# A change to a kernel

A Trainium2 kernel in Tile for eight cores. Each change is traced through the code before it is run; then its result is given, and at the end why.

## The inputs

From the reference program:

~~~python
kernel_name = 'mk_recurrent_d1_jaxref_r4_177763'
_drawn_inputs = setup_float32
def setup_float32(seed: int=0):
    np.random.seed(seed)
    _w = jnp.asarray
    def _L0_attn_setup():
        import jax, jax.numpy as jnp
        import numpy as np
        D_INNER = 512
        D_STATE = 16
        DT_RANK = 128
        BATCH = 2
        SEQLEN = 512
        key = jax.random.key(0)
        ks = jax.random.split(key, 5)
        x = jax.random.normal(ks[0], (BATCH, SEQLEN, D_INNER), dtype=jnp.float32)
        x_proj_w = jax.random.normal(ks[1], (DT_RANK + 2 * D_STATE, D_INNER), dtype=jnp.float32) * (1.0 / np.sqrt(D_INNER))
        dt_proj_w = jax.random.normal(ks[2], (D_INNER, DT_RANK), dtype=jnp.float32) * (1.0 / np.sqrt(DT_RANK))
        dt_proj_b = jax.random.normal(ks[3], (D_INNER,), dtype=jnp.float32) * 0.1
        a_init = jnp.broadcast_to(jnp.arange(1, D_STATE + 1, dtype=jnp.float32)[None, :], (D_INNER, D_STATE))
        A_log = jnp.log(a_init)
        D_param = jnp.ones((D_INNER,), dtype=jnp.float32)
        return {'x': x, 'x_proj_w': x_proj_w, 'dt_proj_w': dt_proj_w, 'dt_proj_b': dt_proj_b, 'A_log': A_log, 'D_param': D_param}
    _L0_attn_in = _L0_attn_setup()
    def _L0_ffn_setup():
        import jax, jax.numpy as jnp
        import numpy as np
        N, S, D = (8, 512, 512)
        O = 512
        E = 8
        K = 2
        key = jax.random.key(0)
        ks = jax.random.split(key, 5)
        scale_in = 1.0 / np.sqrt(D)
        x = jax.random.normal(ks[0], (N, S, D), dtype=jnp.float32)
        gate_w = jax.random.uniform(ks[1], (D, E), dtype=jnp.float32, minval=-scale_in, maxval=scale_in)
        gate_b = jax.random.uniform(ks[2], (E,), dtype=jnp.float32, minval=-scale_in, maxval=scale_in)
        expert_w = jax.random.uniform(ks[3], (E, D, O), dtype=jnp.float32, minval=-scale_in, maxval=scale_in)
        expert_b = jax.random.uniform(ks[4], (E, O), dtype=jnp.float32, minval=-scale_in, maxval=scale_in)
        return {'x': x, 'gate_w': gate_w, 'gate_b': gate_b, 'expert_w': expert_w, 'expert_b': expert_b}
    _L0_ffn_in = _L0_ffn_setup()
    _d = {'L0_attn_x': _L0_attn_in['x'], 'L0_attn_x_proj_w': _L0_attn_in['x_proj_w'], 'L0_attn_dt_proj_w': _L0_attn_in['dt_proj_w'], 'L0_attn_dt_proj_b': _L0_attn_in['dt_proj_b'], 'L0_attn_A_log': _L0_attn_in['A_log'], 'L0_attn_D_param': _L0_attn_in['D_param'], 'L0_ffn_gate_w': _L0_ffn_in['gate_w'], 'L0_ffn_gate_b': _L0_ffn_in['gate_b'], 'L0_ffn_expert_w': _L0_ffn_in['expert_w'], 'L0_ffn_expert_b': _L0_ffn_in['expert_b']}
    _x0 = _d['L0_attn_x']
    _d['L0_attn_x'] = jax.random.normal(jax.random.fold_in(jax.random.key(0), 1), (16, 512, 512), dtype=_x0.dtype)
    del _x0
    return _d
def setup_float32(seed=0):
    import zlib
    import numpy as np
    out = dict(_drawn_inputs(seed))
    spreads = {'L0_attn_D_param': (1.0, 0.2)}
    factors = {}
    for name, (base, spread) in spreads.items():
        noise = np.random.default_rng([zlib.crc32(name.encode()), seed]).standard_normal(out[name].shape)
        drawn = base * np.exp(spread * noise) if base else spread * noise
        out[name] = jnp.asarray(drawn.astype(out[name].dtype))
    for name, factor in factors.items():
        out[name] = (out[name] * factor).astype(out[name].dtype)
    return out
def setup_inputs():
    return {k: jnp.asarray(v).astype(jnp.bfloat16) for k, v in setup_float32(0).items()}
~~~

## The kernel

This version passes the check below.

~~~python
from concourse import mybir, bass
from concourse.masks import make_identity
dt = mybir.dt
ALU = mybir.AluOpType
AF = mybir.ActivationFunctionType
AX = mybir.AxisListType
BF = dt.bfloat16
F32 = dt.float32
EPS = 1e-5
NT = 23
def input_shard_spec():
    return {"L0_attn_x": (("core_a", "core_b", "hbm"), None, None)}
def kernel(tc, ins, outs):
    nc = tc.nc
    x = ins["L0_attn_x"]
    out = outs[0]
    groups = [list(range(8))]
    cm = tc.tile_pool(name="cst", bufs=1)
    cst = cm.__enter__()
    cw = tc.tile_pool(name="wrk", bufs=3)
    wrk = cw.__enter__()
    ce_ = tc.tile_pool(name="early", bufs=1)
    early = ce_.__enter__()
    cp = tc.tile_pool(name="ps", bufs=1, space=bass.MemoryType.PSUM)
    ps = cp.__enter__()
    cd = tc.tile_pool(name="dram", bufs=1, space=bass.MemoryType.DRAM)
    dram = cd.__enter__()
    UNITS = [(0, 1, 0, 2), (1, 1, 0, 2), (2, 2, 0, 1), (2, 2, 1, 1)]
    xs = early.tile([128, 8, 512], BF, name="xs")
    xv = x.rearrange("b (kt p par) d -> par b p kt d", par=2, p=128)
    wxp = early.tile([128, 512], BF, name="wxp")
    wxb = early.tile([32, 512], BF, name="wxb")
    wdt = early.tile([128, 4, 128], BF, name="wdt")
    alog = early.tile([128, 4, 16], BF, name="alog")
    bdt_row = early.tile([1, 512], BF, name="bdt_row")
    dpar_row = early.tile([1, 512], BF, name="dpar_row")
    gw = early.tile([128, 4, 8], BF, name="gw")
    gb_row = early.tile([1, 8], BF, name="gb_row")
    nc.sync.dma_start(out=xs[:, 0:2, :], in_=xv[0, 0])
    nc.scalar.dma_start(out=xs[:, 2:4, :], in_=xv[0, 1])
    nc.sync.dma_start(out=xs[:, 4:6, :], in_=xv[1, 0])
    nc.scalar.dma_start(out=xs[:, 6:8, :], in_=xv[1, 1])
    nc.sync.dma_start(out=gw[:], in_=ins["L0_ffn_gate_w"].rearrange("(c p) e -> p c e", p=128))
    nc.sync.dma_start(out=wxp[:], in_=ins["L0_attn_x_proj_w"][0:128, :])
    nc.sync.dma_start(out=wxb[:], in_=ins["L0_attn_x_proj_w"][128:160, :])
    nc.sync.dma_start(out=wdt[:], in_=ins["L0_attn_dt_proj_w"].rearrange("(c p) r -> p c r", p=128))
    nc.sync.dma_start(out=bdt_row[:], in_=ins["L0_attn_dt_proj_b"][:].unsqueeze(0))
    nc.sync.dma_start(out=gb_row[:], in_=ins["L0_ffn_gate_b"][:].unsqueeze(0))
    nc.sync.dma_start(out=dpar_row[:], in_=ins["L0_attn_D_param"][:].unsqueeze(0))
    nc.sync.dma_start(out=alog[:], in_=ins["L0_attn_A_log"].rearrange("(c p) n -> p c n", p=128))
    ident = cst.tile([128, 128], BF, name="ident")
    make_identity(nc, ident[:])
    ones = cst.tile([128, 128], BF, name="ones")
    nc.vector.memset(ones[:], 1.0)
    mhalf = cst.tile([128, 8], F32, name="mhalf")
    nc.vector.memset(mhalf[:], -0.5)
    zeros = early.tile([128, 512], BF, name="zeros")
    nc.vector.memset(zeros[:], 0.0)
    xsl = dram.tile([NT * 128, 512], BF, name="xsl")
    ysl = dram.tile([NT * 128, 512], BF, name="ysl")
    def zfill(i0, i1):
        nc.sync.dma_start(out=xsl[i0 * 128:i1 * 128, :].rearrange("(i p) d -> p i d", p=128),
                          in_=zeros[:].unsqueeze(1).broadcast_to([128, i1 - i0, 512]))
    zfill(0, NT)
    dcat = cst.tile([128, 4, 3, 512], BF, name="dcat")
    nc.vector.memset(dcat[:, :, 2, :].rearrange("p c (b k) -> p c b k", b=2)[:, :, :, 0:1], 1e30)
    duo = cst.tile([128, 4, 2, 258], BF, name="duo")
    nc.vector.memset(duo[:, :, :, 0:1], 0.0)
    tri = early.tile([128, 128], BF, name="tri")
    nc.gpsimd.affine_select(out=tri[:], in_=ones[:], compare_op=ALU.is_gt, fill=0.0, base=0, pattern=[[1, 128]], channel_multiplier=-1)
    iota8 = early.tile([128, 8], F32, name="iota8")
    nc.gpsimd.iota(iota8[:], pattern=[[1, 8]], base=0, channel_multiplier=0, allow_small_or_imprecise_dtypes=True)
    iotaT = early.tile([128, NT], F32, name="iotaT")
    nc.gpsimd.iota(iotaT[:], pattern=[[1, NT]], base=0, channel_multiplier=0, allow_small_or_imprecise_dtypes=True)
    iotaP = early.tile([128, 1], F32, name="iotaP")
    nc.gpsimd.iota(iotaP[:], pattern=[[0, 1]], base=0, channel_multiplier=1, allow_small_or_imprecise_dtypes=True)
    am = cst.tile([128, 4, 16], F32, name="am")
    pg = ps.tile([128, 8, 8], F32, name="pg", tag="y", bufs=1)
    xTs = {}
    wxpT = early.tile([128, 4, 160], BF, name="wxpT")
    wdtT = early.tile([128, 512], BF, name="wdtT")
    mv = early.tile([128, 8, 2], F32, name="mv")
    stt = early.tile([128, 8, 6], F32, name="stt")
    rstd = early.tile([128, 8], F32, name="rstd")
    nmr = early.tile([128, 8], F32, name="nmr")
    xn = cst.tile([128, 8, 512], BF, name="xn")
    xnT = cst.tile([128, 4, 1024], BF, name="xnT")
    dtT = early.tile([128, 1024], BF, name="dtT")
    bcT = early.tile([32, 1024], BF, name="bcT")
    scr = dram.tile([32, 1024], BF, name="scr")
    cols = cst.tile([128, 24], F32, name="cols")
    be = cst.tile([128, 16, 512], BF, name="be")
    ce = cst.tile([128, 16, 512], BF, name="ce")
    co = cst.tile([128, 16, 512], BF, name="co")
    bct = cst.tile([128, 8, 32], F32, name="bct")
    dut = cst.tile([128, 8, 512], BF, name="dut")
    diagB = cst.tile([128, 4, 16, 128], BF, name="diagB")
    diagD = cst.tile([128, 4, 128], BF, name="diagD")
    diagS = cst.tile([128, 4, 128], BF, name="diagS")
    k2 = lambda ap: ap.rearrange("p (b k) -> p b k", b=2)
    ACP = nc.scalar.copy
    VCP = nc.vector.tensor_copy
    def gate_tr(t, eng):
        pt = ps.tile([128, 4, 128], BF, name="ptx", tag="m", bufs=3)
        for c in range(4):
            nc.tensor.transpose(pt[:, c, :], xs[:, t, c * 128:(c + 1) * 128], ident[:])
        xT = early.tile([128, 4, 128], BF, name="xT", bufs=3)
        eng(xT[:], pt[:])
        xTs[t] = xT
    def gate_mm(t):
        for c in range(4):
            nc.tensor.matmul(pg[:, t, :], xTs[t][:, c, :], gw[:, c, :], start=(t == 0 and c == 0), stop=(t == 7 and c == 3))
    def keep_warm(n):
        pw = ps.tile([128, 512], F32, name="pw", tag="u", bufs=3)
        for i in range(n):
            nc.tensor.matmul(pw[:], ones[:], zeros[:], start=True, stop=True)
    def tr_wxp():
        pt = ps.tile([128, 4, 160], BF, name="ptw", tag="m", bufs=3)
        for c in range(4):
            nc.tensor.transpose(pt[:, c, 0:128], wxp[:, c * 128:(c + 1) * 128], ident[:])
            nc.tensor.transpose(pt[:, c, 128:160], wxb[:, c * 128:(c + 1) * 128], ident[0:32, 0:32])
        ACP(wxpT[:], pt[:])
    def tr_wdt():
        pt = ps.tile([128, 512], BF, name="ptd", tag="m", bufs=3)
        for c in range(4):
            nc.tensor.transpose(pt[:, c * 128:(c + 1) * 128], wdt[:, c, :], ident[:])
        ACP(wdtT[:], pt[:])
    def pcol():
        pc = ps.tile([128, 512], F32, name="pcol", tag="m", bufs=3)
        for c in range(4):
            nc.tensor.matmul(pc[:, c:c + 1], bdt_row[0:1, c * 128:(c + 1) * 128], ones[0:1, 0:1], start=(c == 0), stop=False)
        for c in range(4):
            nc.tensor.matmul(pc[:, 4 + c:5 + c], dpar_row[0:1, c * 128:(c + 1) * 128], ones[0:1, 0:1], start=False, stop=False)
        for c in range(4):
            nc.tensor.matmul(pc[:, 8:16], ones[:], gw[:, c, :], start=False, stop=False)
        nc.tensor.matmul(pc[:, 16:24], ones[0:1, :], gb_row[:], start=False, stop=True)
        ACP(cols[:], pc[:, 0:24])
    def stat_a(h0):
        sl = slice(h0, h0 + 4)
        nc.vector.tensor_scalar(rstd[:, sl], mv[:, sl, 1], EPS, None, ALU.add)
        nc.gpsimd.tensor_tensor(rstd[:, sl], rstd[:, sl], mhalf[:, sl], ALU.pow)
    def stat_b(h0):
        sl = slice(h0, h0 + 4)
        nc.vector.scalar_tensor_tensor(nmr[:, sl], mv[:, sl, 0], -1.0, rstd[:, sl], ALU.mult, ALU.mult)
    def norm(t):
        nc.vector.tensor_scalar(xn[:, t, :], xs[:, t, :], rstd[:, t:t + 1], nmr[:, t:t + 1], ALU.mult, ALU.add)
    def xn_tr(t, eng):
        pt = ps.tile([128, 4, 128], BF, name="ptx", tag="m", bufs=3)
        for c in range(4):
            nc.tensor.transpose(pt[:, c, :], xn[:, t, c * 128:(c + 1) * 128], ident[:])
        eng(xnT[:, :, t * 128:(t + 1) * 128], pt[:])
    def proj_dt(par, eng):
        sl = slice(par * 512, par * 512 + 512)
        pm = ps.tile([128, 512], F32, name="pdt", tag="u", bufs=3)
        for c in range(4):
            nc.tensor.matmul(pm[:], wxpT[:, c, 0:128], xnT[:, c, sl], start=(c == 0), stop=(c == 3))
        eng(dtT[:, sl], pm[:])
    def proj_bc(par, eng):
        sl = slice(par * 512, par * 512 + 512)
        pm = ps.tile([128, 512], F32, name="pbc", tag="u", bufs=3)
        for c in range(4):
            nc.tensor.matmul(pm[0:32, :], wxpT[:, c, 128:160], xnT[:, c, sl], start=(c == 0), stop=(c == 3))
        eng(bcT[:, sl], pm[0:32, :])
        nc.sync.dma_start(out=scr[:, sl], in_=bcT[:, sl])
    def bcast(n0, n1):
        nsl = slice(n0, n1)
        nc.sync.dma_start(out=be[:, nsl, :], in_=scr[n0:n1, 511:1023].partition_broadcast(128))
        nc.sync.dma_start(out=co[:, nsl, :], in_=scr[16 + n0:16 + n1, 512:1024].partition_broadcast(128))
        nc.sync.dma_start(out=ce[:, nsl, :], in_=scr[16 + n0:16 + n1, 0:512].partition_broadcast(128))
    def tr_bc():
        pb = ps.tile([128, 8, 32], BF, name="pbct", tag="m", bufs=3)
        for t in range(8):
            nc.tensor.transpose(pb[:, t, :], bcT[:, t * 128:(t + 1) * 128], ident[0:32, 0:32])
        VCP(bct[:], pb[:])
    def soft(c):
        for par in range(2):
            pm = ps.tile([128, 512], F32, name="pdl", tag="u", bufs=3)
            nc.tensor.matmul(pm[:], wdtT[:, c * 128:(c + 1) * 128], dtT[:, par * 512:par * 512 + 512], start=True, stop=True)
            nc.scalar.activation(dcat[:, c, par, :], pm[:], AF.Softplus, bias=cols[:, c:c + 1])
    dues = {}
    def prep_a(c):
        nc.vector.tensor_tensor(k2(dcat[:, c, 2, :])[:, :, 1:256], k2(dcat[:, c, 0, :])[:, :, 1:256],
                                k2(dcat[:, c, 1, :])[:, :, 0:255], ALU.add)
        due = wrk.tile([128, 512], BF, name="due", bufs=1)
        dues[c] = due
        nc.vector.tensor_tensor(due[:], dcat[:, c, 0, :], xnT[:, c, 0:512], ALU.mult)
        nc.vector.tensor_tensor(duo[:, c, :, 1:257], k2(dcat[:, c, 1, :]), k2(xnT[:, c, 512:1024]), ALU.mult)
    def prep_b(c, eng):
        pt = ps.tile([128, 4, 128], BF, name="ptu", tag="m", bufs=3)
        for k in range(4):
            nc.tensor.transpose(pt[:, k, :], dues[c][:, k * 128:(k + 1) * 128], ident[:])
        eng(dut[:, 0:4, c * 128:(c + 1) * 128], pt[:])
    def prep_odd(c, eng):
        pt = ps.tile([128, 4, 128], BF, name="ptu", tag="m", bufs=3)
        for k in range(4):
            nc.tensor.transpose(pt[:, k, :], duo[:, c, k // 2, 1 + (k % 2) * 128:129 + (k % 2) * 128], ident[:])
        eng(dut[:, 4:8, c * 128:(c + 1) * 128], pt[:])
    def mk_diag(q, nv):
        for i in range(8):
            n, k = q * 2 + i // 4, i % 4
            if i >= nv:
                nc.scalar.activation(diagB[:, k, n, :], ident[:], AF.Copy, scale=bct[:, k, n:n + 1])
            else:
                nc.vector.tensor_scalar(diagB[:, k, n, :], ident[:], bct[:, k, n:n + 1], None, ALU.mult)
    GRP = [(u, q) for u in range(4) for q in range(8)]
    NG = len(GRP)
    st8 = [dict() for _ in range(NG)]
    yt = {}
    def blk(u, i):
        c0, ncn, b0, nb = UNITS[u]
        if ncn == 1:
            return i, c0, i
        return b0 * 2 + i % 2, c0 + i // 2, (i % 2) * 2 + i // 2
    def bc4(u, a, nsl):
        c0, ncn, b0, nb = UNITS[u]
        v = a[:, nsl, :].rearrange("p n (b k) -> p n b k", b=2)
        if ncn == 2:
            v = v[:, :, b0:b0 + 1, :].broadcast_to([128, 2, 2, 256])
        return v
    f4 = lambda ap: ap.rearrange("p n (b k) -> p n b k", b=2)
    def exps(i, js=(0, 1)):
        u, q = GRP[i]
        c0, ncn, b0, nb = UNITS[u]
        if 0 in js:
            st8[i]["E"] = wrk.tile([128, 3, 2, 512], BF, name="E")
        E = st8[i]["E"]
        for j in js:
            n = q * 2 + j
            if ncn == 1:
                ii = [nc.scalar.activation(E[:, :, j, :], dcat[:, c0, :, :], AF.Exp, scale=am[:, c0, n:n + 1])]
            else:
                ii = [nc.scalar.activation(E[:, :, j, s * 256:(s + 1) * 256], dcat[:, c0 + s, :, b0 * 256:(b0 + 1) * 256],
                                           AF.Exp, scale=am[:, c0 + s, n:n + 1]) for s in range(2)]
    def mulG(i):
        u, q = GRP[i]
        G = wrk.tile([128, 2, 512], BF, name="G")
        st8[i]["G"] = G
        nc.gpsimd.tensor_tensor(f4(G[:]), bc4(u, co, slice(q * 2, q * 2 + 2)), f4(st8[i]["E"][:, 1]), ALU.mult)
    def mulTa(i):
        u, q = GRP[i]
        c0, ncn, b0, nb = UNITS[u]
        t1 = wrk.tile([128, 2, 512], BF, name="t1", bufs=2)
        st8[i]["t1"] = t1
        if ncn == 1:
            du = duo[:, c0, :, 0:256]
        else:
            du = duo[:, c0:c0 + 2, b0, 0:256]
        nc.vector.tensor_tensor(f4(t1[:]), bc4(u, be, slice(q * 2, q * 2 + 2)), du.unsqueeze(1).broadcast_to([128, 2, 2, 256]), ALU.mult)
    def mulTb(i):
        t1 = st8[i]["t1"]
        nc.vector.tensor_tensor(t1[:], t1[:], st8[i]["E"][:, 0], ALU.mult)
    def udiag(i, j):
        u, q = GRP[i]
        up = ps.tile([128, 512], F32, name="u", tag="u", bufs=3)
        st8[i]["u", j] = up
        for m in range(4):
            k, c, _ = blk(u, m)
            nc.tensor.matmul(up[:, m * 128:(m + 1) * 128], dut[:, k, c * 128:(c + 1) * 128], diagB[:, k, q * 2 + j, :],
                             start=(m == 0), stop=False)
    def uident(i, j):
        nc.tensor.matmul(st8[i]["u", j][:], ident[:], st8[i]["t1"][:, j, :], start=False, stop=True)
    def scan(i, j):
        if j == 0:
            st8[i]["h"] = wrk.tile([128, 2, 512], BF, name="h", bufs=2)
        nc.vector.tensor_tensor_scan(st8[i]["h"][:, j, :], st8[i]["E"][:, 2, j, :], st8[i]["u", j][:], 0.0, ALU.mult, ALU.add)
    def mulPe(i):
        nc.vector.tensor_tensor(st8[i]["G"][:], st8[i]["G"][:], st8[i]["h"][:], ALU.mult)
    def mulPo(i):
        u, q = GRP[i]
        po = wrk.tile([128, 2, 512], BF, name="po")
        st8[i]["po"] = po
        eng = nc.vector if i in DVE_PO else nc.gpsimd
        eng.tensor_tensor(f4(po[:]), bc4(u, ce, slice(q * 2, q * 2 + 2)), f4(st8[i]["h"][:]), ALU.mult)
    def start_y(u):
        y = ps.tile([128, 8, 128], F32, name="y", tag="y", bufs=1)
        yt[u] = y
        for par in range(2):
            for m in range(4):
                k, c, o = blk(u, m)
                t = par * 4 + k
                nc.tensor.matmul(y[:, par * 4 + o, :], xnT[:, c, t * 128:(t + 1) * 128], diagD[:, c, :], start=(m == 0), stop=False)
        for m in range(4):
            k, c, o = blk(u, m)
            nc.tensor.matmul(y[:, 4 + o, :], diagS[:, k, :], dut[:, 4 + k, c * 128:(c + 1) * 128], start=False, stop=False)
    def yacc(i):
        u, q = GRP[i]
        if q == 0:
            start_y(u)
        y = yt[u]
        for j in range(2):
            for par in range(2):
                src = st8[i]["G"] if par else st8[i]["po"]
                for m in range(4):
                    _, _, o = blk(u, m)
                    nc.tensor.matmul(y[:, par * 4 + o, :], src[:, j, m * 128:(m + 1) * 128], ident[:], start=False,
                                     stop=(q == 7 and j == 1 and m == 3))
    lg = early.tile([128, 8, 8], F32, name="lg")
    lt = early.tile([128, 8, 8], F32, name="lt")
    B88 = [128, 8, 8]
    bt = lambda ap: ap.unsqueeze(1).broadcast_to(B88)
    be_ = lambda ap: ap.unsqueeze(2).broadcast_to(B88)
    mx = early.tile([128, 8, 8], F32, name="mx")
    ix = early.tile([128, 8, 8], dt.uint32, name="ix")
    ixf = early.tile([128, 2, 8], F32, name="ixf")
    oh = early.tile([128, 2, 8, 8], F32, name="oh")
    sel = early.tile([128, 9, 8], BF, name="sel")
    nc.vector.memset(sel[:, 8, :], 0.0)
    o8 = early.tile([128, 8], F32, name="o8")
    nc.vector.memset(o8[:], 1.0)
    pr = ps.tile([128, 9, 8], F32, name="pr", tag="m", bufs=3)
    ci = early.tile([128, 2, 8], dt.int32, name="ci")
    ntl = early.tile([128, 8], F32, name="ntl")
    incl = early.tile([128, 8], F32, name="incl")
    sb8 = early.tile([128, 8], F32, name="sb8")
    S = early.tile([128, 8, 8], F32, name="S")
    slot = cst.tile([128, 2, 8], dt.int32, name="slot")
    sk = early.tile([128, 2, 8, 8], F32, name="sk")
    sf = early.tile([128, 2, 8], F32, name="sf")
    ge = early.tile([8, NT, 8], F32, name="ge")
    ef = early.tile([8, NT], F32, name="ef")
    eid = cst.tile([1, NT], dt.int32, name="eid")
    ohT = cst.tile([8, NT], BF, name="ohT")
    bcp = early.tile([128, 4, 16], F32, name="bcp")
    bcs = early.tile([128, 4], F32, name="bcs")
    def route_a():
        nc.vector.tensor_tensor(lg[:], pg[:], be_(rstd[:]), ALU.mult)
        nc.vector.tensor_tensor(lt[:], bt(cols[:, 8:16]), be_(nmr[:]), ALU.mult)
        nc.vector.tensor_tensor(lt[:], lt[:], bt(cols[:, 16:24]), ALU.add)
        nc.vector.tensor_tensor(lg[:], lg[:], lt[:], ALU.add)
        for t in range(8):
            nc.vector.max(mx[:, t, :], lg[:, t, :])
        for t in range(8):
            nc.vector.max_index(ix[:, t, :], mx[:, t, :], lg[:, t, :])
        nc.vector.tensor_copy(ixf[:], ix[:, :, 0:2].rearrange("p t k -> p k t"))
        for k in range(2):
            nc.vector.tensor_tensor(oh[:, k], bt(iota8[:]), be_(ixf[:, k, :]), ALU.is_equal)
        nc.vector.tensor_tensor(sel[:, 0:8], oh[:, 0], oh[:, 1], ALU.add)
    def route_pe():
        nc.tensor.matmul(pr[:], tri[:], sel[:], start=True, stop=False)
        for t in range(8):
            nc.tensor.matmul(pr[:, t + 1:9, :], ones[:], sel[:, t:t + 1, :].broadcast_to([128, 8 - t, 8]), start=False, stop=(t == 7))
    def route_b():
        V = nc.vector
        V.tensor_scalar(ci[:, 0], pr[:, 8, :], 127.0, None, ALU.add)
        V.tensor_scalar(diagD[:, 0, :], ident[:], cols[:, 4:5], None, ALU.mult)
        V.tensor_scalar(ci[:, 1], ci[:, 0], 7, None, ALU.logical_shift_right)
        V.tensor_scalar(diagD[:, 1, :], ident[:], cols[:, 5:6], None, ALU.mult)
        V.tensor_copy(ntl[:], ci[:, 1])
        V.tensor_scalar(diagD[:, 2, :], ident[:], cols[:, 6:7], None, ALU.mult)
        V.tensor_tensor_scan(incl[:], o8[:], ntl[:], 0.0, ALU.mult, ALU.add)
        V.tensor_scalar(diagD[:, 3, :], ident[:], cols[:, 7:8], None, ALU.mult)
        V.tensor_tensor(sb8[:], incl[:], ntl[:], ALU.subtract)
        V.tensor_tensor(bcp[:], bct[:, 4:8, 0:16], bct[:, 4:8, 16:32], ALU.mult)
        V.scalar_tensor_tensor(S[:], bt(sb8[:]), 128.0, pr[:, 0:8, :], ALU.mult, ALU.add)
        V.reduce_sum(bcs[:], bcp[:], axis=AX.X)
        for k in range(2):
            V.tensor_tensor(sk[:, k], S[:], oh[:, k], ALU.mult)
        V.tensor_scalar(diagS[:, 0, :], ident[:], bcs[:, 0:1], None, ALU.mult)
        for k in range(2):
            V.reduce_sum(sf[:, k], sk[:, k], axis=AX.X)
        V.tensor_scalar(diagS[:, 1, :], ident[:], bcs[:, 1:2], None, ALU.mult)
        V.tensor_copy(slot[:], sf[:])
    def route_c():
        V = nc.vector
        V.tensor_tensor(ge[:], iotaT[0:8, :].unsqueeze(2).broadcast_to([8, NT, 8]), incl[0:8, :].unsqueeze(1).broadcast_to([8, NT, 8]), ALU.is_ge)
        V.tensor_scalar(diagS[:, 2, :], ident[:], bcs[:, 2:3], None, ALU.mult)
        V.reduce_sum(ef[:], ge[:], axis=AX.X)
        V.tensor_scalar(diagS[:, 3, :], ident[:], bcs[:, 3:4], None, ALU.mult)
        V.tensor_scalar(ef[:], ef[:], 7.0, None, ALU.min)
        V.tensor_copy(eid[:], ef[0:1, :])
        V.tensor_scalar(ohT[:], ef[:], iotaP[0:8, 0:1], None, ALU.is_equal)
    ms = tc.manual_schedule()
    ms.__enter__()
    warm = early.tile([128, 1], BF, name="warm")
    nc.scalar.activation(warm[:], ones[:, 0:1], AF.Exp)
    keep_warm(4)
    for t in range(4):
        gate_tr(t, ACP)
        keep_warm(1)
        if t > 0:
            gate_mm(t - 1)
    tr_wxp()
    gate_mm(3)
    gate_tr(4, ACP)
    keep_warm(2)
    tr_wdt()
    gate_mm(4)
    keep_warm(3)
    nc.scalar.activation(am[:], alog[:], AF.Exp)
    for t in range(8):
        nc.vector.bn_stats(stt[:, t, :], xs[:, t, :])
        if t > 0:
            nc.vector.bn_aggr(mv[:, t - 1, :], stt[:, t - 1, :])
        if t == 4:
            stat_a(0)
    stat_b(0)
    nc.vector.bn_aggr(mv[:, 7, :], stt[:, 7, :])
    norm(0)
    stat_a(4)
    for t in range(1, 4):
        norm(t)
    for t in range(4):
        xn_tr(t, ACP)
    pcol()
    stat_b(4)
    for t in range(4, 8):
        norm(t)
    xn_tr(4, VCP)
    xn_tr(5, ACP)
    xn_tr(6, VCP)
    xn_tr(7, ACP)
    nc.scalar.activation(warm[:], ones[:, 0:1], AF.Softplus)
    proj_dt(0, ACP)
    proj_bc(0, VCP)
    proj_dt(1, ACP)
    proj_bc(1, VCP)
    bcast(0, 2)
    bcast(2, 4)
    for q in range(1, 4):
        bcast(q * 4, q * 4 + 4)
    for t in range(5, 8):
        gate_tr(t, VCP)
        if t == 6:
            soft(0)
        if t > 5:
            gate_mm(t - 1)
    tr_bc()
    gate_mm(7)
    soft(1)
    route_a()
    nc.vector.tensor_scalar(am[:], am[:], -1.0, None, ALU.mult)
    prep_a(0)
    soft(2)
    route_pe()
    soft(3)
    prep_b(0, VCP)
    route_b()
    mk_diag(0, 8)
    mulTa(0)
    exps(0)
    udiag(0, 0)
    udiag(0, 1)
    route_c()
    def scatter(t):
        for k in range(2):
            ii = nc.gpsimd.indirect_dma_start(out=xsl[:, :], out_offset=bass.IndirectOffsetOnAxis(ap=slot[:, k, t:t + 1], axis=0),
                                              in_=xn[:, t, :], in_offset=None)
            tc.declare_no_dep(ii.ins, group="scatter", reason="the slots of all tokens are distinct")
            tc.add_to_no_dep_group("scatter", ii.ins)
    ce_.__exit__(None, None, None)
    cl = tc.tile_pool(name="late", bufs=1)
    late = cl.__enter__()
    wex = late.tile([128, 8, 4, 512], BF, name="wex")
    web = cst.tile([8, 512], BF, name="web")
    def load_wex(e):
        nc.sync.dma_start(out=wex[:, e], in_=ins["L0_ffn_expert_w"][e].rearrange("(c p) o -> p c o", p=128))
    nc.sync.dma_start(out=web[:], in_=ins["L0_ffn_expert_b"][:, :])
    xgs = {}
    def load_xg(i):
        xg = wrk.tile([128, 2, 512], BF, name="xg", bufs=4)
        i1 = min(NT, i + 2)
        nc.sync.dma_start(out=xg[:, 0:i1 - i, :], in_=xsl[i * 128:i1 * 128, :].rearrange("(i p) d -> p i d", p=128))
        xgs[i] = xgs[i + 1] = xg
    moe = {}
    def moe_a(i):
        xg = xgs[i]
        pt = ps.tile([128, 4, 128], BF, name="ptg", tag="m", bufs=3)
        for c in range(4):
            nc.tensor.transpose(pt[:, c, :], xg[:, i % 2, c * 128:(c + 1) * 128], ident[:])
        xgT = wrk.tile([128, 4, 128], BF, name="xgT", bufs=2)
        moe[i] = xgT
        nc.scalar.copy(xgT[:], pt[:])
    def moe_b(i):
        e = nc.tensor.value_load(eid[0:1, i:i + 1], min_val=0, max_val=7)
        z = ps.tile([128, 512], F32, name="z", tag="m", bufs=3)
        nc.tensor.matmul(z[:], ohT[:, i:i + 1].broadcast_to([8, 128]), web[:], start=True, stop=False)
        for c in range(4):
            nc.tensor.matmul(z[:], moe[i][:, c, :], wex[:, bass.ds(e, 1), c, :], start=False, stop=(c == 3))
        moe[i] = z
    def moe_c(i):
        r = wrk.tile([128, 512], BF, name="r", bufs=2)
        nc.scalar.activation(r[:], moe[i][:], AF.Relu)
        nc.sync.dma_start(out=ysl[i * 128:(i + 1) * 128, :], in_=r[:])
    yks = {}
    def gather(t):
        yk = wrk.tile([128, 2, 512], BF, name="yk", tag="xg", bufs=4)
        yks[t] = yk
        for k in range(2):
            nc.gpsimd.indirect_dma_start(out=yk[:, k], out_offset=None, in_=ysl[:, :],
                                         in_offset=bass.IndirectOffsetOnAxis(ap=slot[:, k, t:t + 1], axis=0))
    g = xn
    def combine_a(t):
        yk = yks[t]
        nc.vector.tensor_tensor(yk[:, 0], yk[:, 0], yk[:, 1], ALU.add)
        nc.scalar.activation(yk[:, 1], yk[:, 0], AF.Tanh, scale=0.25)
    def combine_b(t):
        yk = yks[t]
        nc.vector.scalar_tensor_tensor(g[:, t, :], yk[:, 1], 1.0, yk[:, 0], ALU.add, ALU.mult)
    ysb = cst.tile([128, 8, 256], BF, name="ysb")
    def evac_y(u):
        nc.scalar.activation(ysb[:, :, u * 128:(u + 1) * 128], yt[u][:], AF.Copy, scale=0.25)
    net = {}
    def open_net(sems):
        if "ev" not in net:
            cl.__exit__(None, None, None)
            net["pool"] = tc.tile_pool(name="late2", bufs=1)
            lp = net["pool"].__enter__()
            net["ev"] = [lp.tile([128, 8, 1024], BF, name=f"every{i}") for i in range(2)]
        else:
            net["cm"].__exit__(None, None, None)
        net["cm"] = tc.collective(replica_groups=groups, shared_outs=[e[:] for e in net["ev"]], sems=sems)
        net["cc"] = net["cm"].__enter__()
    ov = out.rearrange("(r b) (kt p par) d -> r par b p kt d", r=8, par=2, p=128)
    def bcast_out(i, ev, piece):
        cc = net["cc"]
        inc = cc.remote_dma_broadcast_einops(ev, piece.rearrange("p t d -> p (t d)"), remote_sem=cc.sems[i],
                                             repeat="R p f -> S p R f")
        cc.wait_inc(cc.sems[i], inc, acquire=[ev])
    def send01():
        csl = slice(0, 256)
        for par in range(2):
            bcast_out(par, net["ev"][par][:], ysb[:, par * 4:par * 4 + 4, :])
        for par in range(2):
            for r in range(8):
                nc.sync.dma_start(out=ov[r, par, :, :, :, csl].rearrange("b p kt d -> p (b kt) d"),
                                  in_=net["ev"][par][:, r, :].rearrange("p (k d) -> p k d", d=256))
    def send_b(b, piece):
        csl = slice(256, 512)
        ev = net["ev"][b]
        if b == 0:
            bcast_out(0, ev[:], piece)
        else:
            for par in range(2):
                bcast_out(1 + par, ev[:, :, par * 512:par * 512 + 512], piece[:, par * 2:par * 2 + 2, :])
        for par in range(2):
            for r in range(8):
                eng = nc.scalar if b == 1 and r % 2 else nc.sync
                eng.dma_start(out=ov[r, par, b, :, :, csl],
                              in_=ev[:, r, par * 512:par * 512 + 512].rearrange("p (k d) -> p k d", d=256))
    xrs = {}
    xvo = x.rearrange("b (kt p par) d -> par p b kt d", par=2, p=128)
    def load_x(key, csl, bsl):
        nb = bsl.stop - bsl.start
        w = csl.stop - csl.start
        xr = wrk.tile([128, 4 * nb, w], BF, name=f"xr{key}", bufs=1)
        xrs[key] = xr
        for par in range(2):
            for b in range(nb):
                o = par * 2 * nb + b * 2
                nc.sync.dma_start(out=xr[:, o:o + 2, :], in_=xvo[par, :, bsl.start + b, :, csl])
    def finish01():
        csl = slice(0, 256)
        xr = xrs[0]
        nc.vector.tensor_tensor(ysb[:], ysb[:], g[:, :, csl], ALU.mult)
        nc.vector.tensor_tensor(ysb[:], ysb[:], xr[:], ALU.add)
        send01()
    pre_x = {}
    pieces = {}
    def evac_b():
        piece = wrk.tile([128, 4, 256], BF, name="piece", bufs=1)
        pieces[2] = piece
        nc.scalar.activation(piece[:], yt[2][:].rearrange("p (t s) d -> p t (s d)", s=2), AF.Copy, scale=0.25)
    def finish_b(u):
        b0 = UNITS[u][2]
        csl = slice(256, 512)
        xr = xrs[1 + b0]
        if u == 2:
            piece = pieces[2][:]
        else:
            piece = wrk.tile([128, 2, 512], BF, name="pc3", tag="xg", bufs=4)[:].rearrange("p t (k d) -> p (t k) d", d=256)
        y4 = yt[u][:].rearrange("p (t s) d -> p t (s d)", s=2)
        for par in range(2):
            s = slice(par * 2, par * 2 + 2)
            t0 = par * 4 + b0 * 2
            if u == 2:
                nc.vector.tensor_tensor(piece[:, s, :], piece[:, s, :], g[:, t0:t0 + 2, csl], ALU.mult)
            else:
                nc.vector.scalar_tensor_tensor(piece[:, s, :], y4[:, s, :], 0.25, g[:, t0:t0 + 2, csl], ALU.mult, ALU.mult)
        nc.vector.tensor_tensor(piece, piece, xr[:], ALU.add)
        send_b(b0, piece)
    hooks = {i: [] for i in range(NG)}
    hookA = {i: [] for i in range(NG)}
    hookB = {i: [] for i in range(NG)}
    for i in range(4):
        hooks[i] += [lambda e=i: load_wex(2 * e), lambda e=i: load_wex(2 * e + 1)]
    for i in range(6):
        hooks[i].append(lambda q=i + 2: mk_diag(q, 3))
    hooks[0].append(lambda: prep_odd(0, ACP))
    for t in range(3, 8):
        hooks[(t - 3) // 2].append(lambda t=t: scatter(t))
    for c in range(1, 4):
        hooks[4 * c].append(lambda c=c: prep_a(c))
        hookA[4 * c + 1].append(lambda c=c: prep_b(c, ACP))
        hookA[4 * c + 2].append(lambda c=c: prep_odd(c, ACP))
    hooks[2].append(lambda: load_xg(0))
    for i in range(NT):
        it = 3 + i // 2 if i < 6 else 6 + int((i - 6) / 1.65)
        if i % 2 == 0 and i + 2 < NT:
            hooks[it].append(lambda i=i: load_xg(i + 2))
        hookA[it].append(lambda i=i: moe_a(i))
        hookB[it + 1].append(lambda i=i: moe_b(i))
        hookA[it + 1].insert(0, lambda i=i: moe_c(i))
    hooks[13] += [lambda: load_x(0, slice(0, 256), slice(0, 2)), lambda: load_x(1, slice(256, 512), slice(0, 1)),
                  lambda: load_x(2, slice(256, 512), slice(1, 2))]
    for t in range(8):
        hooks[17 + t // 2].append(lambda t=t: gather(t))
        hooks[18 + t // 2].append(lambda t=t: combine_a(t))
        hookB[20 + t // 2].append(lambda t=t: combine_b(t))
    hooks[18].append(lambda: open_net(2))
    hooks[23].append(finish01)
    hooks[28].append(lambda: open_net(3))
    hooks[28].append(lambda: finish_b(2))
    DVE_PO = {0, 1, 2, 17, 18, 19, 20}
    mulTb(0)
    uident(0, 0)
    uident(0, 1)
    scatter(0)
    mulTa(1)
    exps(1)
    scatter(1)
    mulG(0)
    scatter(2)
    mk_diag(1, 4)
    for i in range(NG):
        nx = i + 1 < NG
        scan(i, 0)
        if nx:
            mulG(i + 1)
            udiag(i + 1, 0)
            mulTb(i + 1)
        for f in hookB[i]:
            f()
        scan(i, 1)
        if i + 2 < NG:
            mulTa(i + 2)
            exps(i + 2)
        mulPe(i)
        mulPo(i)
        if i > 0:
            yacc(i - 1)
            if GRP[i - 1] in ((0, 7), (1, 7)):
                evac_y(GRP[i - 1][0])
            if GRP[i - 1] == (2, 7):
                evac_b()
        if nx:
            uident(i + 1, 0)
            udiag(i + 1, 1)
            uident(i + 1, 1)
        for f in hookA[i]:
            f()
        for f in hooks[i]:
            f()
    yacc(NG - 1)
    finish_b(3)
    ms.__exit__(None, None, None)
    net["cm"].__exit__(None, None, None)
    for m in (cd, cp, net["pool"], cw, cm):
        m.__exit__(None, None, None)
~~~

## The check

Each version is built for the chip and then run in the instruction-level simulator with its race detector on. The run must end, and the outputs must be finite and agree with the reference within bounds. A version can fail by a data race, a semaphore race, a deadlock, NaN or inf, wrong values, a read of memory that it has not written, or a refusal by the build. The simulator fills memory that was never written with NaN and refuses most reads of bytes that still belong to an earlier tile. Tile gives a tile its slot at its first write; tiles of one tag take their slots in the order in which the code first writes them, while other ready work may be reordered; a deadlock over slots is found when the kernel is built.

## Change 1, to the kernel above

~~~diff
--- before.py
+++ after.py
@@ -416,8 +416,6 @@
     proj_bc(1, VCP)
     bcast(0, 2)
     bcast(2, 4)
-    for q in range(1, 4):
-        bcast(q * 4, q * 4 + 4)
     for t in range(5, 8):
         gate_tr(t, VCP)
         if t == 6:
@@ -581,8 +579,11 @@
     hooks = {i: [] for i in range(NG)}
     hookA = {i: [] for i in range(NG)}
     hookB = {i: [] for i in range(NG)}
-    for i in range(4):
-        hooks[i] += [lambda e=i: load_wex(2 * e), lambda e=i: load_wex(2 * e + 1)]
+    bcast(4, 8)
+    hooks[1].append(lambda: bcast(8, 12))
+    hooks[3].append(lambda: bcast(12, 16))
+    for e in range(8):
+        hooks[1 + e // 3].append(lambda e=e: load_wex(e))
     for i in range(6):
         hooks[i].append(lambda q=i + 2: mk_diag(q, 3))
     hooks[0].append(lambda: prep_odd(0, ACP))
@@ -592,9 +593,9 @@
         hooks[4 * c].append(lambda c=c: prep_a(c))
         hookA[4 * c + 1].append(lambda c=c: prep_b(c, ACP))
         hookA[4 * c + 2].append(lambda c=c: prep_odd(c, ACP))
-    hooks[2].append(lambda: load_xg(0))
+    hooks[3].append(lambda: load_xg(0))
     for i in range(NT):
-        it = 3 + i // 2 if i < 6 else 6 + int((i - 6) / 1.65)
+        it = 5 + int(i / 1.8)
         if i % 2 == 0 and i + 2 < NT:
             hooks[it].append(lambda i=i: load_xg(i + 2))
         hookA[it].append(lambda i=i: moe_a(i))
@@ -603,14 +604,14 @@
     hooks[13] += [lambda: load_x(0, slice(0, 256), slice(0, 2)), lambda: load_x(1, slice(256, 512), slice(0, 1)),
                   lambda: load_x(2, slice(256, 512), slice(1, 2))]
     for t in range(8):
-        hooks[17 + t // 2].append(lambda t=t: gather(t))
-        hooks[18 + t // 2].append(lambda t=t: combine_a(t))
-        hookB[20 + t // 2].append(lambda t=t: combine_b(t))
-    hooks[18].append(lambda: open_net(2))
-    hooks[23].append(finish01)
-    hooks[28].append(lambda: open_net(3))
-    hooks[28].append(lambda: finish_b(2))
-    DVE_PO = {0, 1, 2, 17, 18, 19, 20}
+        hooks[19 + t // 2].append(lambda t=t: gather(t))
+        hooks[20 + t // 2].append(lambda t=t: combine_a(t))
+        hookB[22 + t // 2].append(lambda t=t: combine_b(t))
+    hooks[19].append(lambda: open_net(2))
+    hooks[25].append(finish01)
+    hooks[29].append(lambda: open_net(3))
+    hooks[29].append(lambda: finish_b(2))
+    DVE_PO = {0, 1, 2, 19, 20, 21, 22}
     mulTb(0)
     uident(0, 0)
     uident(0, 1)
~~~

### Trace

1. The diff by hunk.
 - Hunk 1 drops `bcast(4,8)`, `bcast(8,12)` and `bcast(12,16)` from the prologue. They touch `be`, `co`, `ce` (pool `cst`) and DRAM `scr`, on the sync queue.
 - Hunk 2 issues `bcast(4, 8)` after the hook dicts, `bcast(8, 12)` in `hooks[1]` and `bcast(12, 16)` in `hooks[3]`. `load_wex(e)` moves to `hooks[1 + e // 3]`.
 - Hunk 3 moves `load_xg(0)` to `hooks[3]` and sets `it = 5 + int(i / 1.8)`. This moves tags `xg` and `xgT`, PSUM tag `m`, `r` and `ysl`.
 - Hunk 4 moves gather, `combine_a` and `combine_b` by +2, `open_net(2)` 18→19, `finish01` 23→25, `open_net(3)` and `finish_b(2)` 28→29, and `DVE_PO` to {0,1,2,19..22}.

2. Is each row of `be`/`co`/`ce` written before its first read? Readers take rows `q*2 .. q*2+2`. `mulTa(i + 2)` runs in iteration i, `mulG(i+1)` in iteration i, `mulPo(i)` in iteration i.
 - Rows 0..3 (q=0,1) still come from the prologue; `mulTa(0)`, `mulTa(1)` and `mulG(0)` use only those.
 - Rows 4..7: the first reader is `mulTa(2)` in iteration 0. `bcast(4, 8)` stands before `mulTb(0)` and the loop.
 - Rows 8..11: the first reader is `mulTa(4)` in iteration 2. `hooks[1]` ends iteration 1, so the write precedes it.
 - Rows 12..15: the first reader is `mulTa(6)` in iteration 4, after `hooks[3]`.
 Writes precede reads in the code everywhere, so the tracker makes each a read-after-write dependency.

3. Does the late `bcast` read something already freed? Its source is `scr`, allocated by `dram.tile([32, 1024]...)`, closed only by `cd` at the very end. `bcT`, in the closed `early` pool, is read by `proj_bc` and `tr_bc`, both earlier in the code. Destinations are in `cst`. Columns `511:1023` and `0:512` are covered by the two `scr[:, sl]` writes, so no unwritten bytes are read.

4. `load_wex`: hooks[1] holds e=0,1,2, hooks[2] 3,4,5 and hooks[3] 6,7. The first reader is `moe_b(0)` in `hookB[6]`, whose dynamic index may reach any expert; all eight are issued by iteration 3. The `e=e` binding keeps each index. `wex` lies over `early`, whose last users (`route_c`, `soft(3)`) stand before the loop, so its wait depends on nothing later.

5. Could the sync queue block itself? In order it has web, `bcast(4,8)`, then iteration 1's `bcast(8,12)` and three wex loads, then three more, then `bcast(12,16)`, two wex loads and `load_xg(0)`. The last waits for the scatters. Those are at `hooks[(t - 3) // 2]`: t=3,4 in 0; 5,6 in 1; 7 in 2. The gpsimd work ahead of them does not wait on rows 12..15: up to iteration 2, `mulG(3)` is the furthest. No cycle.

6. The new `it`, run by hand: i=0,1→5; 2,3→6; 4,5→7; 6,7→8; 8→9; 9,10→10; 11,12→11; 13,14→12; 15,16→13; 17→14; 18,19→15; 20,21→16; 22→17. If 9/1.8 or 18/1.8 rounded below the integer, a group could hold i=8,9 or i=17,18, still at most two.
 Is `load_xg` always before its `moe_a`? Within an iteration hookA runs before hooks, so the load needs a strictly earlier iteration. Pairs: load 2 in 5, used in 6; load 10 in 9, used in 10 by moe_a(10), while moe_a(9) uses pair 8 (loaded in 8); load 18 in 13, used in 15; load 22 in 16, used in 17. `load_xg(0)` in 3 is used in 5. The dict has each key when asked.

7. Slots of `xgT` (2) and PSUM `m` (3). `hookA[k]` is [moe_c of group k-1, prep, moe_a of group k]; `hookB[k+1]` has the `moe_b`s. Middle trip k=10: hookB[10] first-writes z(8), with xgT(8) made in hookA[9]. hookA[10] relus z(8), runs prep_odd(2) on one slot, then moe_a(9) and moe_a(10) each use a slot, freed by ScalarE copies. hookB[11] needs two z slots, both freed by copies already issued. With two z alive, udiag and yacc use tags `u` and `y`, not `m`. moe_c reversed by `insert(0` reads z(10) before z(9), both already produced by PE. No allocation waits on a later release. The last trip: z(22) in hookB[18], relu in hookA[18].

8. Do gathers come after every `ysl` write? moe_c(22) stores in hookA[18]; gather(0) is in hooks[19]. The gathered range is the whole `ysl[:, :]`, so all 23 stores are dependencies, and all are earlier in the code.

9. Tag `xg`, 4 slots, with `yk`: gathers 0,1 in hooks[19], 2,3 in 20, 4,5 in 21, 6,7 in 22. Gather(4) needs yk(0), freed by `combine_b(0)` in hookB[22], later in the code. Does this deadlock? Gpsimd stalls at gather(4) at the end of iteration 21. VectorE must reach `combine_b(0)`: in between are iteration 21's work (G(21), issued in iteration 20), `scan(22, 0)` and `mulTb(23)`, none fed by gpsimd after the stall. `mulG(22)` stands in iteration 21 before hooks[21]. hooks[21]'s `combine_a(2),(3)` need gathers 2 and 3, issued in 20. So the stall clears.
 Gather(6) in hooks[22] needs `combine_b(2)` in hookB[23]. Ahead of it VectorE has mulPe(22) with G(22), mulPo(22) (22 is in `DVE_PO`), and `combine_a(4),(5)`, whose gathers were freed by `combine_b(0),(1)`. `scan(23,0)` needs PE, whose yacc(21) needs po(21), on VectorE through `DVE_PO`. It clears. po(23) on gpsimd is queued behind gather(7), which needs only `combine_b(3)`, earlier on VectorE than anything waiting on po(23).

10. `DVE_PO` now gives po(17), po(18) to GpSimd: operands `ce`, `h`, `po` are all SBUF, bf16, legal there. GpSimd is not stalled until gather(0) in 19, whose sources do not depend on later gpsimd work.

11. `open_net(2)` closes `late`: the last wex read is `moe_b(22)` in hookB[18], before hooks[19]. `every0` and `every1` take 2×16 KiB, the 32 KiB of `wex`.
 `finish01` in hooks[25] needs every g: `combine_b(6),(7)` are in hookB[25], earlier in that iteration. `ysb` was evacuated in iterations 8 and 16; `load_x` ran in 13.
 `open_net(3)` in 29 closes the first collective after `send01`, and `finish_b(2)` follows it in the list; `pieces[2]` comes from iteration 24. `start_y(3)` in iteration 25 follows `evac_b`, and for u == 2 `finish_b` reads `piece`, never PSUM. The inside of `tc.collective` is not printed; the order of its calls is kept.
 The `pc3` tile takes an `xg` slot after all yk's are combined.

12. Weighing. Every moved write precedes its readers in code order and each slot wait has an earlier-queued or reachable release. The riskiest place is the gather against `combine_b` slot loop, closed by `hookB[22 + t // 2]` with `DVE_PO` covering 19..22. The riskiest new access is `mulTa(6)` on rows 12..13, closed by `hooks[3].append(lambda: bcast(12, 16))`. The residual risk is the collective timing around `open_net`. The forecast is a pass.

Verdict before the run: it passes the check (chance of passing: 88 in 100).

### Result

The version passed the check.

## Why change 1 passed

A near version read memory that it had not written, or went out of bounds:

~~~text
concourse.bass_interp.WorkerFailure: Worker process crashed during simulation: 1 (exit code 1), 2 (exit code 1), 3 (exit code 1), 4 (exit code 1), 5 (exit code 1), 6 (exit code 1), 7 (exit code 1), 8 (exit code 1)
Worker 1 raised RuntimeError: Attempt to read data for sbuf tensor be_169 (id: 37) accessed memory that's uninitialized
(The other workers' errors are in this exception's `raised`, and on stderr.)
~~~

From that version to this one:

~~~diff
--- before.py
+++ after.py
@@ -580,7 +580,7 @@
     hookA = {i: [] for i in range(NG)}
     hookB = {i: [] for i in range(NG)}
-    hooks[0].append(lambda: bcast(4, 8))
-    hooks[3].append(lambda: bcast(8, 12))
-    hooks[5].append(lambda: bcast(12, 16))
+    bcast(4, 8)
+    hooks[1].append(lambda: bcast(8, 12))
+    hooks[3].append(lambda: bcast(12, 16))
     for e in range(8):
         hooks[1 + e // 3].append(lambda e=e: load_wex(e))
~~~

The easiest break is a row of `be`, `co` or `ce` read before its broadcast is issued. `mulTa(i + 2)` runs in the middle of iteration i, and `hooks[i]` runs at the end of it. `mulTa` takes `slice(q * 2, q * 2 + 2)`, so rows 4, 8 and 12 of `be` are first read by `mulTa(2)`, `mulTa(4)` and `mulTa(6)`, in iterations 0, 2 and 4.

In this version `bcast(4, 8)` stands before the loop, and the other two are in `hooks[1]` and `hooks[3]`. Each write is therefore traced before its first reader, and Tile turns the pair into a dependency. `mulG` and `mulPo` read `co` and `ce` no earlier than that.

The near version has `hooks[0]`, `hooks[3]` and `hooks[5]`. There each broadcast follows the first reader in the code: `mulTa(2)` precedes `hooks[0]`, `mulTa(4)` precedes `hooks[3]`, and `mulTa(6)` precedes `hooks[5]`. Tile has no earlier write to wait for. The message names `be_169` as uninitialized, which fits. The first such read is likely `mulTa(2)`, since the message does not give the instruction.

The rule comes from the code order and the language's tracking of earlier accesses. `scr`, the source, stays open until `cd` closes.

The trace in hindsight. The forecast was right. Step 2 decided it: it named `mulTa(2)`, `mulTa(4)` and `mulTa(6)` in iterations 0, 2 and 4 as first readers, and placed each broadcast before them. Recounting the `it` table, the gather and `combine_b` iterations, the `DVE_PO` change and the 32 KiB of `wex` agrees with the trace. Step 11 left the inside of `tc.collective` open because it is not printed. The pass settles, for the simulator, that doubt and the `xg` slot loop of step 9; a chip run is not run.

To carry over. When loads move from a prologue into per-iteration hooks, find the first reader of each slice with its lookahead (here `mulTa(i + 2)`), and check that the hook runs earlier in the code than that reader, not merely in the same iteration.
